# A change to a kernel

A Trainium2 kernel in raw Bass. Each change is traced through the code before it is run; then its result is given, and at the end why.

## The kernel

This version passes the check below. Parts that the changes do not touch are left out, as marked.

~~~python
from contextlib import ExitStack
import numpy as np
import concourse.bass as bass
from concourse import mybir
F32 = mybir.dt.float32
BF16 = mybir.dt.bfloat16
I32 = mybir.dt.int32
I16 = mybir.dt.int16
ALU = mybir.AluOpType
ACT = mybir.ActivationFunctionType
AX = mybir.AxisListType
P = 128
TILES = 5
EDGES = P * TILES
WIN = 32
WIN_BITS = 5
PARTS = 3
PICK = PARTS * WIN
TERMS = 6
SLOTS = 4
AHEAD = SLOTS - 1
PAIR = 2
GB = 7
LB = 2
STRIDE = 12
SLACK = 8
LATE = 16384
EPS = 1e-5
START = SLOTS
NUMBERS = 6
PREP = 12
BEYOND_STEPS = 9
def gnn_kernel(nc, x, src_t, dst_t, dst, eattr_t, w_node, w_node_t, w_e1, b_e1, w_e2, b_e2,
               wa1, ba1, wa2, ba2, bias, ln_g, ln_b, ident, ones, window_row, part_mask, ones_bf, first_node, out):
    N, C = x.shape
    L = w_node.shape[0]
    E = dst.shape[0]
    S = E // EDGES
    ROUNDS = S // SLOTS
    T = E // P
    BLOCKS = -(-N // P)
    GROUPS = BLOCKS // GB
    LGROUPS = BLOCKS // LB
    ROWS = LB * P
    LATEST = latest(S, N)
    LOOPED = len(looped(S, N))
    NPAD = BLOCKS * P
    FULL = N // P
    REST = N - FULL * P
    assert S * EDGES == E and S == ROUNDS * SLOTS + 1 and S % 5 == 0 and GROUPS * GB == BLOCKS
    assert GROUPS % 2 == 0 and BLOCKS % LB == 0 and ROUNDS * SLOTS % STRIDE == 0 and N + LATE < 1 << 15
    assert REST > 0 and WIN == 1 << WIN_BITS
    SP_ROWS = S // 5
    COPIES = S + AHEAD
    AFTER = list(range(LOOPED, LGROUPS))
    TURNS = [LGROUPS - len(AFTER) // 2, len(AFTER) // 2]
    A = eattr_t.shape[0]
    MSG = TILES * 3 * C
    ACC = max(NPAD, 8200 + T)
    HALF = ACC // 2
    ATTR = TERMS * A
    K = PICK + ATTR + PARTS
    BOTTOM = slice(PICK, P)
    SPLIT = 625 if (A * E // P) % 625 == 0 else A * E // P // 15
    SPLITS = A * E // P // SPLIT
    BLANK = BLOCKS // (SPLITS - 1)
    assert SPLITS * SPLIT * P == A * E and SPLITS % 2 == 1 and BLANK * (SPLITS - 1) == BLOCKS and 6 * SPLIT <= SLOTS * MSG and K <= P and PICK % 32 == 0
    ctx = ExitStack()
    with ctx:
        sb = lambda name, shape, dt=F32: ctx.enter_context(nc.sbuf_tensor(name, shape, dt))
        ps = lambda name, shape: ctx.enter_context(nc.psum_tensor(name, shape, F32))
        sem = lambda name: ctx.enter_context(nc.semaphore(name))
        dram = lambda name, shape, dt=F32: nc.dram_tensor(name, shape, dt, kind="Internal").ap()
        table = dram("gather_table", [2 * NPAD, 2 * C])
        ptable = dram("p_table", [L * NPAD, PARTS, C], BF16)
        attr_d = dram("attr_parts", [PARTS, A * E], BF16)
        rel_d = dram("dst_minus_base", [S, EDGES], I16)
        number_d = dram("supertile_numbers", [NUMBERS, S])
        acc = sb("acc", [P, ACC])
        h = sb("h", [P, BLOCKS, C])
        src_all = sb("src_all", [P, T + AHEAD * TILES], I32)
        rel_all = sb("rel_all", [P, T])
        base_i = sb("base_i", [1, S], I32)
        add_base = sb("add_base", [1, S + AHEAD], I32)
        start_i = sb("start_i", [1, S], I32)
# ... lines 86 to 109 left out
        msg = [msg_all[:, k * MSG:(k + 1) * MSG].rearrange("p (j f) -> p j f", j=TILES)
               for k in range(SLOTS)]
        rel_ring = sb("rel_ring", [PICK, SLOTS * EDGES], I16)
        rel = [rel_ring[:, k * EDGES:(k + 1) * EDGES] for k in range(SLOTS)]
        left_ring = sb("left_ring", [P, SLOTS * EDGES], BF16)
        left = [left_ring[:, k * EDGES:(k + 1) * EDGES] for k in range(SLOTS)]
        right = sb("right", [P, SLOTS, 2 * C], BF16)
        ain = msg_all[:, 0:2 * SPLIT].rearrange("p (u n) -> p u n", u=2)
        alow = msg_all[:, 2 * SPLIT:3 * SPLIT]
        apart = msg_all[:, 3 * SPLIT:6 * SPLIT].bitcast(BF16).rearrange("p (u t n) -> p u t n", u=2, t=PARTS)
        z = sb("z", [P, TILES, C])
        zw = sb("zw", [P, TILES, C])
        logit = sb("logit", [P, 2, TILES])
        a = sb("a", [P, 2, TILES])
# ... lines 124 to 173 left out
        s_gat = [sem(f"gathered{k}") for k in range(SLOTS)]
# ... lines 175 to 184 left out
        s_sc = sem("messages_summed")
# ... lines 186 to 203 left out
        s_lw = [sem(f"new_tables_written{u}") for u in range(2)]
        s_xg = [sem(f"x_group_landed{u}") for u in range(2)]
        s_o = sem("output_group_ready")
        s_out = [sem(f"output_written{u}") for u in range(2)]
        s_blank = sem("odd_layers_table_blank")
        s_src = sem("src_landed")
        s_lp = [sem(f"new_p_table_written{u}") for u in range(2)]
        s_cur = sem(
"layer_constants_ready")
        block = ctx.enter_context(nc.Block())
        W_DMAS = 16 * (9 + 3 * L)
        LOADS = 16 * (2 + PARTS)
        PAIR_LOADS = 16 * (1 + PAIR + PARTS)
        IN_DMAS = 4 + SLOTS + 2 + 2 * TERMS + PARTS
        ASTEPS, BSTEPS, TSTEPS = 4, 5, 5
        LSTEPS = 5
        def done(l, s):
            return l * S + s + (START + 1)
        def freed(l, s, ring):
            return l * S + s + (START + 1 - ring)
        def uses(l, i, k):
            return l * (ROUNDS + (k == 0)) + i
        def pair_landed(l, i, k):
            p = k // PAIR
            whole = ROUNDS * PAIR_LOADS + (LOADS if p == 0 else 0)
            alone = isinstance(i, int) and i == ROUNDS
            return l * whole + i * PAIR_LOADS + (LOADS if alone else PAIR_LOADS)
        def mark(eng):
            eng.sem_inc(s_mark, 1)
        def supertiles(eng, stages, nodes=(), between=None):
            last = S - 1 + max((lag for lag, _ in stages), default=0)
            def rounds(i, first):
                for k in range(SLOTS):
                    for lag, body in stages:
                        body(i + (k - lag) // SLOTS, i * SLOTS + (k - lag), (k - lag) % SLOTS)
                    if first is not None:
                        g, r = first
                        for at, body in nodes:
                            if at == r * SLOTS + k:
                                body(g - LATEST, 0, g - LATEST, g * STRIDE - 1)
            for n in [*range(SLOTS)]:
                for lag, body in stages:
                    if n >= lag:
                        body(0, n - lag, n - lag)
            per = STRIDE // SLOTS
            plain = min(LATEST * per, ROUNDS) if nodes else ROUNDS
            with eng.Fori(1, plain) as i:
                rounds(i, None)
            if nodes and LOOPED:
                with eng.Fori(LATEST, LATEST + LOOPED - 1) as g:
                    for r in range(per):
                        rounds(g * per + r, (g, r))
                for r in range(per):
                    rounds((LATEST + LOOPED - 1) * per + r, (LATEST + LOOPED - 1, r))
            for n in range(ROUNDS * SLOTS, last + 1):
                for lag, body in stages:
                    if n - lag < S:
                        body((n - lag) // SLOTS, n - lag, (n - lag) % SLOTS)
            if between is not None:
                between()
            turns = sorted((STRIDE * (e // 2 * 2) + at + e % 2, e, order) for e in range(len(AFTER))
                           for order, (at, _) in enumerate(nodes))
            for _, e, order in turns:
                nodes[order][1](AFTER[e], e % 2, e // 2 + (LOOPED if e % 2 == 0 else 0), S - 1)
        def first_groups(eng, *stages):
            last = GROUPS - 1 + max(lag for lag, _ in stages)
            peel = -(-max(lag for lag, _ in stages) // 2) * 2
# ... lines 271 to 282 left out
        def first_transpose_bank(u):
            return (upd_ps, out_ps)[u]
        def group_done(l, q):
            return l * LGROUPS + q + 2
        def group_freed(l, q, u):
            return l * LGROUPS + q + (1 - u)
        def composite(l):
            return upd_ps[0:C, l // 2, (l % 2) * 2 * C:(l % 2 + 1) * 2 * C]
        def update_bank(u):
            return (upd_ps, out_ps)[u][:, 0, :]
        def transpose_bank(u):
            return (upd_ps, out_ps)[u][0:C, 1, 0:ROWS]
        def acc_group(q):
            return acc[:, bass.ds(q * ROWS, ROWS)]
        def h_group(q):
            return h[:, bass.ds(q * LB, LB), :]
        def beyond_total(eng):
            return eng.value_load(total_i[0:1, 0:1], min_val=0, max_val=S * BLOCKS * (P // WIN))
        def beyond(eng, l, body, total=None, after=None):
            mark(eng)
            if total is None:
                total = beyond_total(eng)
            with eng.If(total > 0):
                with eng.Fori(0, S) as s:
                    more = eng.value_load(more_i[0:1, bass.ds(s, 1)], min_val=0, max_val=BLOCKS * (P // WIN))
                    with eng.If(more > 0):
                        first = eng.value_load(first_i[0:1, bass.ds(s, 1)], min_val=0,
                                               max_val=S * BLOCKS * (P // WIN))
                        with eng.Fori(0, more) as v:
                            body(s, v, l * total + first + v)
                        eng.nop()
                    eng.nop()
                if after is not None:
                    after()
                eng.nop()
            eng.nop()
        rel_row = rel_d.rearrange("(o s) n -> o (s n)", o=1)
        attr_rows = attr_d.rearrange("t (a e) -> (t a) e", a=A)
        def edge_loads(eng, s, k, many, landed):
            width = many * EDGES
            ring = slice(k * EDGES, k * EDGES + width)
            eng.dma_start(rel_ring[:, ring], rel_row[:, bass.ds(s * EDGES, width)].to_broadcast([PICK, width])).then_inc(landed, 16)
            at = PICK
            for parts in range(PARTS, 0, -1):
                eng.dma_start(left_ring[at:at + parts * A, ring],
                              attr_rows[0:parts * A, bass.ds(s * EDGES, width)]).then_inc(landed, 16)
                at += parts * A
        def tab_view():
            return zr_ps[:, :, :].rearrange("p b (u f) -> p (b u) f", u=2)
        def zr_tile(par, j): return zr_ps[:, 2 * par + j // 4, (j % 4) * 2 * C:(j % 4 + 1) * 2 * C]
        def zr_all(par): return zr_ps[:, 2 * par:2 * par + 2, :].rearrange("p b (j f) -> p (b j) f", j=4)
        def z_part(par): return zr_all(par)[:, 0:TILES, 0:C]
        def r_part(par): return zr_all(par)[:, 0:TILES, C:2 * C]
        def dst_flat(): return acc[0:SP_ROWS, 0:5 * EDGES].bitcast(I32)
        def st_rel(): return acc[0:SP_ROWS, 3200:3200 + 5 * EDGES // 2].bitcast(I16)
        def number(r): return acc[0:SP_ROWS, 4800:4800 + NUMBERS * 5].rearrange("p (r n) -> p r n", n=5)[:, r, :]
        def numbers(): return acc[0:SP_ROWS, 4800:4800 + NUMBERS * 5].rearrange("p (r n) -> p r n", n=5)
        def st_base(): return acc[0:SP_ROWS, 4840:4845]
        def st_top(): return acc[0:SP_ROWS, 4845:4850]
        def st_first(): return acc[0:SP_ROWS, 4850:4855]
        def st_next(): return acc[0:SP_ROWS, 4855:4860]
        def off_all(): return acc[:, 5000:5000 + S]
        def number_row(r): return acc[0:1, 5640 + (r - 2) * S:5640 + (r - 1) * S]
        def dst_cols(): return acc[:, 8200:8200 + T].bitcast(I32)
        wa2_c, bias_c, g_c, b_c = (cur[:, n * C:(n + 1) * C] for n in range(4))
        ba2_c, floor_c, row_c = (cur[:, 4 * C + n:4 * C + n + 1] for n in range(3))
        @block.sync
        def _(sp):
            flat_in = eattr_t.rearrange("a e -> (a e)").rearrange("(p n) -> p n", p=P)
            flat_out = attr_d.rearrange("t (p n) -> p t n", p=P)
            sp.dma_start(dst_flat(), dst.rearrange("(p n) -> p n", p=SP_ROWS)).then_inc(s_dst, 16)
            sp.dma_start(st_first(), first_node.rearrange("(p n) -> p n", p=SP_ROWS)).then_inc(s_dst, 16)
            for u in range(2):
                sp.dma_start(ain[:, u, :], flat_in[:, u * SPLIT:(u + 1) * SPLIT]).then_inc(s_ai[u], 16)
# ... lines 357 to 360 left out
            for k in range(SLOTS):
                sp.dma_start(left[k][PICK + ATTR:K, :], ones_bf[0:PARTS, :]).then_inc(s_in, 16)
            sp.dma_start(pidx[:, :], window_row).then_inc(s_in, 16)
            def split_io(c, u, more, piece):
                sp.wait_ge(s_as_, 4 * c + 5)
                mark(sp)
                sp.dma_start(flat_out[:, :, bass.ds(c * SPLIT, SPLIT)], apart[:, u, :, :]).then_inc(s_ao[u], 16)
                if more:
                    sp.dma_start(ain[:, u, :], flat_in[:, bass.ds(c * SPLIT + 2 * SPLIT, SPLIT)]).then_inc(s_ai[u], 16)
                if piece:
                    sp.dma_start(table[bass.ds(NPAD + c * BLANK * P, BLANK * P)].rearrange("(b p) f -> p b f", p=P),
                                 zeros[:, 0:2 * C].unsqueeze(1).to_broadcast([P, BLANK, 2 * C])).then_inc(s_blank, 16)
            split_io(0, 0, True, True)
            sp.dma_start(src_all[:, 0:T], src_t).then_inc(s_src, 16)
            sp.wait_ge(s_base_w, 32)
            sp.dma_start(off_all(), number_d[0].partition_broadcast(P)).then_inc(s_base_r, 16)
            sp.dma_start(start_off[:, :], number_d[1].partition_broadcast(P)).then_inc(s_base_r, 16)
            sp.dma_start(acc[0:1, 5640:5640 + (NUMBERS - 2) * S], number_d[2:NUMBERS].rearrange("r n -> (r n)").unsqueeze(0)).then_inc(s_base_r, 16)
            split_io(1, 1, True, True)
            with sp.Fori(1, SPLITS // 2 - 1) as c2:
                for u in range(2):
# ... lines 382 to 384 left out
            split_io(SPLITS - 1, 0, False, False)
            for u in range(2):
                sp.wait_ge(s_ao[u], 16 * ((SPLITS + 1 - u) // 2) + 16)
            for u in range(2):
                sp.wait_ge(s_tw[u], GROUPS * 16 + 32)
            sp.wait_ge(s_prep, PREP)
            with sp.Fori(0, L) as l:
                for u in range(2):
                    sp.wait_ge(s_lp[u], l * TURNS[u] * 16 + 16)
                sp.wait_ge(s_acc, done(l, -1))
                mark(sp)
                def load_right(k, p_row, landed):
                    sp.dma_start(right[0:PICK, k, 0:C], ptable[bass.ds(p_row, WIN)].rearrange("n t c -> (n t) c")).then_inc(landed, 16)
                def window(s, v, c):
                    node = sp.value_load(start_i[0:1, bass.ds(s, 1)], min_val=0, max_val=N + WIN)
                    sp.wait_ge(s_bs, c * BEYOND_STEPS + 1)
                    row_ = nc.s_assert_within(node + v * WIN + l * NPAD, 0, L * NPAD - WIN)
                    edge_loads(sp, s, 0, 1, s_bd)
                    load_right(0, row_, s_bd)
# ... lines 404 to 406 left out
                round_rows = []
                def step(i, s, k):
                    alone = isinstance(i, int) and i == ROUNDS
                    if k % PAIR:
                        return
                    if k == 0:
                        _, bases = nc.values_load_multi_w_load_instructions(
                            base_i[0:1, bass.ds(s, 1 if alone else SLOTS)], engines=[mybir.EngineType.SP],
                            min_val=0, max_val=N - 1)
                        round_rows[:] = [nc.s_assert_within(base + l * NPAD, 0, L * NPAD - WIN) for base in bases]
                    width = 1 if alone else PAIR
                    sp.wait_ge(s_zr, freed(l, s + width - 1, SLOTS))
                    for n in range(width):
                        load_right(k + n, round_rows[k + n], s_ld[k // PAIR])
                supertiles(sp, [(0, step)])
            for u in range(2):
                sp.wait_ge(s_out[u], 16 + 16 * TURNS[u] + (16 if (len(AFTER) - 1) % 2 == u else 0))
        @block.gpsimd
        def _(pool):
            pool.memset(wraw[:, :, :], 0.0)
            pool.memset(wn[:, :, :], 0.0)
# ... lines 428 to 432 left out
            pool.memset(eps_c[:, :], EPS)
            for l in range(L):
                pool.memset(every[:, l, 4 * C + 1:4 * C + 2], 0.0 if l < L - 1 else -3.0e38)
                pool.memset(every[:, l, 4 * C + 2:4 * C + 3], float(l % 2 * NPAD))
            for l in range(L + 1):
                pool.memset(table_row[:, l:l + 1], float(l % 2 * NPAD))
            pool.iota(iota_w[:, :], pattern=[[1, WIN]], base=0, channel_multiplier=0,
                      allow_small_or_imprecise_dtypes=True).then_inc(s_const, 1)
            for u in range(2):
                pool.sem_inc(s_ao[u], 16)
                pool.sem_inc(s_tw[u], 32)
            pool.sem_inc(s_as_, 1)
            def split(out_parts, whole, low, chain, n):
                pool.tensor_copy(out_parts(0), whole).then_inc(chain, 1)
                pool.wait_ge(chain, n + 1)
                pool.tensor_tensor(low, whole, out_parts(0), ALU.subtract).then_inc(chain, 1)
                pool.wait_ge(chain, n + 2)
                mark(pool)
                pool.tensor_copy(out_parts(1), low).then_inc(chain, 1)
                pool.wait_ge(chain, n + 3)
                pool.tensor_tensor(out_parts(2), low, out_parts(1), ALU.subtract).then_inc(chain, 1)
            def split_chunk(c, i, u):
                pool.wait_ge(s_ai[u], 16 * i + 16)
                pool.wait_ge(s_ao[u], 16 * i + 16)
                pool.wait_ge(s_as_, 4 * c + 1)
                mark(pool)
                split(lambda t: apart[:, u, t, :], ain[:, u, :], alow[:, :], s_as_, 4 * c + 1)
# ... lines 460 to 470 left out
                pool.wait_ge(s_tw[u], GROUPS * 16 + 32)
            total = beyond_total(pool)
            with pool.Fori(0, L) as l:
                for u in range(2):
                    pool.wait_ge(s_lw[u], l * TURNS[u] * 16 + 16)
                mark(pool)
                def gather(k, landed, at=None):
                    at = k if at is None else at
                    for j in range(TILES):
                        pool.indirect_dma_start(
                            out=msg[k][:, j, 0:2 * C], out_offset=None, in_=table,
                            in_offset=bass.IndirectOffsetOnAxis(ap=idx[:, at, j:j + 1], axis=0)).then_inc(landed, 16)
                def window(s, v, c):
                    pool.wait_ge(s_bs, c * BEYOND_STEPS + 2)
                    mark(pool)
                    gather(0, s_bg, SLOTS)
                    pool.wait_ge(s_bg, 16 * TILES)
                    mark(pool)
                    pool.inc_swdge_sem([s_bg], [16 * TILES], mode="sub")
                    pool.sem_inc(s_br, 1)
                def beyond_done():
                    pool.wait_ge(s_bi, l + 1)
                beyond(pool, l, window, total, beyond_done)
                def step(i, s, k):
                    pool.wait_ge(s_idx, l * COPIES + s + 1)
                    pool.wait_ge(s_sc, freed(l, s, SLOTS))
                    mark(pool)
                    gather(k, s_gat[k])
                supertiles(pool, [(0, step)])
        @block.scalar
        def _(act):
            act.dma_start(mask[:, :], part_mask).then_inc(s_in, 16)
            act.dma_start(idn[:, :], ident).then_inc(s_in, 16)
            act.dma_start(hT[C:C + 1, 0, :], ones[0:1, 0:GB * P]).then_inc(s_in, 16)
            act.dma_start(hT[C:C + 1, 1, :], ones[0:1, 0:GB * P]).then_inc(s_in, 16)
            act.wait_ge(s_const, 1)
            for t in range(TERMS):
                rows = slice(PICK + t * A, PICK + (t + 1) * A)
                act.dma_start(wraw[rows, :, 0:C], wa1[:, 2 * C:2 * C + A, :].rearrange("l a c -> a l c")).then_inc(s_in, 16)
                act.dma_start(wraw[rows, :, C:2 * C], w_e1.rearrange("l a c -> a l c")).then_inc(s_in, 16)
            for t in range(PARTS):
# ... lines 512 to 524 left out
            for l in range(L):
                at = (l - 1) % L
                act.dma_start(wn[0:C, at, C:2 * C], w_node[l]).then_inc(s_w, 16)
                act.dma_start(wn[C:C + 1, at, 0:C], ba1[l:l + 1]).then_inc(s_w, 16)
                act.dma_start(wn[C:C + 1, at, C:2 * C], b_e2[l:l + 1]).then_inc(s_w, 16)
            act.wait_ge(s_fl, 10)
            act.dma_start(number_d.rearrange("r (p n) -> p r n", p=SP_ROWS), numbers()).then_inc(s_base_w, 16)
# ... lines 532 to 537 left out
            def first_hT(q, i, u):
                act.wait_ge(s_tr, q + 1)
                act.copy(hT[0:C, u, 0:512], first_transpose_bank(u)[0:C, 0, :])
                act.copy(hT[0:C, u, 512:GB * P], first_transpose_bank(u)[0:C, 1, 0:GB * P - 512]).then_inc(s_ht, 1)
            def first_root(q, i, u):
                act.wait_ge(s_ln0v, q + 1)
                act.activation(st[:, 2, :], st[:, 1, :], ACT.Sqrt, bias=eps_c[:, :], scale=1.0 / C).then_inc(s_ln0r, 1)
            def first_stage(q, i, u):
                act.wait_ge(s_ln0, (q + 1) * LSTEPS + 1)
                act.copy(hs[:, u, :, :], h[:, bass.ds(q * GB, GB), :]).then_inc(s_hs, 1)
            def first_rows(q, i, u):
                act.wait_ge(s_tab, q + 1)
                act.wait_ge(s_tw[u], i * 32 + 32)
                act.copy(tabs[:, u, :, :], tab_view()[:, 0:GB, 0:3 * C]).then_inc(s_tabs, 1)
            def first_store(q, i, u):
                rows = lambda t: t[bass.ds(q * (GB * P), GB * P)].rearrange("(b p) f -> p b f", p=P)
                act.wait_ge(s_pp, q * 4 + 5)
                act.dma_start(rows(table), tabs[:, u, :, 0:2 * C]).then_inc(s_tw[u], 16)
                act.dma_start(rows(ptable.rearrange("n t c -> n (t c)")),
                              pparts[:, u, :, :, :].rearrange("p b t c -> p b (t c)")).then_inc(s_tw[u], 16)
# ... lines 558 to 565 left out
            def index_rows(k, s, row):
                return act.activation(idx[:, k, :], src_all[:, bass.ds(s * TILES, TILES)], ACT.Identity, bias=row)
            def first_indices(l):
                for k in range(AHEAD):
                    index_rows(k, k, table_row[:, bass.ds(l, 1)]).then_inc(s_idx, 1)
            first_indices(0)
            with act.Fori(0, L) as l:
                act.wait_ge(s_acc, done(l, -1))
                act.wait_ge(s_cur, l + 1)
                def window(s, v, c):
                    act.wait_ge(s_bs, c * BEYOND_STEPS + 1)
                    index_rows(SLOTS, s, row_c).then_inc(s_bs, 1)
                    act.wait_ge(s_bs, c * BEYOND_STEPS + 4)
                    act.activation(msg[0][:, :, 2 * C:3 * C], r_part(0), ACT.Relu).then_inc(s_bs, 1)
                    act.wait_ge(s_bs, c * BEYOND_STEPS + 6)
                    act.activation(a[:, 0, :], logit[:, 0, :], ACT.Sigmoid, bias=ba2_c).then_inc(s_bs, 1)
                beyond(act, l, window)
                act.wait_ge(s_bi, l + 1)
                def lay_out(i, s, k):
                    act.wait_ge(s_zsum, freed(l, s, SLOTS))
                    index_rows(k, s, row_c).then_inc(s_idx, 1)
                def next_indices():
                    act.wait_ge(s_zsum, done(l, S - 1))
                    mark(act)
                    first_indices(l + 1)
                def pair_loads(s, k, many):
                    edge_loads(act, s, k, many, s_ld[k // PAIR])
                for k in range(0, SLOTS, PAIR):
                    pair_loads(k, k, PAIR)
                def next_pair(i, s, k):
                    ahead = SLOTS - 1
                    if k % PAIR == PAIR - 1 and not (isinstance(s, int) and s + ahead >= S):
                        many = 1 if isinstance(s, int) and s + ahead == S - 1 else PAIR
                        pair_loads(s + ahead, (k + ahead) % SLOTS, many)
                def take_r(i, s, k):
                    act.wait_ge(s_zr, done(l, s))
                    act.wait_ge(s_sc, freed(l, s, SLOTS))
                    act.activation(msg[k][:, :, 2 * C:3 * C], r_part(k % 2), ACT.Relu).then_inc(s_r, 1)
                def attention(i, s, k):
                    act.wait_ge(s_log, done(l, s))
                    act.wait_ge(s_ahot, freed(l, s, 2))
                    act.activation(a[:, k % 2, :], logit[:, k % 2, :], ACT.Sigmoid, bias=ba2_c).then_inc(s_a, 1)
                def indices(i, s, k):
                    n = k + AHEAD
                    lay_out(i + n // SLOTS, s + AHEAD, n % SLOTS)
                def stage_acc(q, u, v, s):
                    act.wait_ge(s_acc, done(l, s))
                    act.wait_ge(s_up, group_freed(l, q, u))
                    act.copy(accs[:, u, :], acc_group(q)).then_inc(s_as, 1)
                def load_x(q, u, v, s):
                    with act.If(l > L - 2):
                        act.wait_ge(s_o, q + (1 - u))
                        if isinstance(q, int) and q == LGROUPS - 1:
                            act.dma_start(xg[:, u, 0, :], x[FULL * P - P:FULL * P, :]).then_inc(s_xg[u], 16)
                            act.dma_start(xg[0:REST, u, 1, :], x[FULL * P:N, :]).then_inc(s_xg[u], 16)
                        else:
                            act.dma_start(xg[:, u, :, :], x[bass.ds(q * ROWS, ROWS)].rearrange("(b p) c -> p b c", p=P)).then_inc(s_xg[u], 16)
                    act.nop()
                def root(q, u, v, s):
                    act.wait_ge(s_var, l * LGROUPS + q + 1)
                    act.activation(pst[:, u, 2, :], pst[:, u, 1, :], ACT.Sqrt, bias=eps_c[:, :], scale=1.0 / C).then_inc(s_root, 1)
                def stage_h(q, u, v, s):
                    with act.If(l < L - 1):
                        act.wait_ge(s_ub, (l * LGROUPS + q + 1) * BSTEPS + 1)
                        act.wait_ge(s_ltr, group_freed(l, q, u))
                        act.copy(hs[:, u, 0:LB, :], h_group(q)).then_inc(s_lhs, 1)
                    act.nop()
                def take_hT(q, u, v, s):
                    with act.If(l < L - 1):
                        act.wait_ge(s_ltr, group_done(l, q))
                        act.wait_ge(s_ltp, group_freed(l, q, u))
                        act.copy(hT[0:C, u, 0:ROWS], transpose_bank(u)).then_inc(s_lht, 1)
                    act.nop()
# ... lines 639 to 674 left out
            def first_transposes(q, i, u):
                pe.wait_ge(s_hs, q + 1)
                mark(pe)
                for j in range(GB):
                    t = pe.transpose(first_transpose_bank(u)[0:C, j // 4, (j % 4) * P:(j % 4 + 1) * P], hs[:, u, j, :], idn[:, :])
                t.then_inc(s_tr, 1)
            def first_product(q, i, u):
                pe.wait_ge(s_ht, q + 1)
                pe.wait_ge(s_tabs, q + 1)
                for j in range(GB):
                    t = pe.matmul(tab_view()[:, j, 0:3 * C], hT[:, u, j * P:(j + 1) * P], wn[:, L - 1, :],
                                  start=True, stop=True)
                t.then_inc(s_tab, 1)
# ... lines 688 to 693 left out
                def zr_product(par, k):
                    for j in range(TILES):
                        t = pe.matmul(zr_tile(par, j), left[k][0:K, j * P:(j + 1) * P], right[0:K, k, :],
                                      start=True, stop=True)
                    return t
                def message_sum(par, k):
                    for j in range(TILES):
                        t = pe.matmul(out_ps[:, par, 0:WIN], msg[k][:, j, C:3 * C], ahot[:, par, j, :],
                                      start=(j == 0), stop=(j == TILES - 1))
                    return t
                def window(s, v, c):
                    pe.wait_ge(s_bs, c * BEYOND_STEPS + 3)
                    zr_product(0, 0).then_inc(s_bs, 1)
                    pe.wait_ge(s_bs, c * BEYOND_STEPS + 8)
                    message_sum(0, 0).then_inc(s_bs, 1)
                beyond(pe, l, window)
                pe.wait_ge(s_bi, l + 1)
                def products(i, s, k):
                    pe.wait_ge(s_ld[k // PAIR], pair_landed(l, i, k))
                    pe.wait_ge(s_pick, done(l, s))
                    pe.wait_ge(s_zsum, freed(l, s, 2))
                    pe.wait_ge(s_r, freed(l, s, 2))
                    zr_product(k % 2, k).then_inc(s_zr, 1)
                def sums(i, s, k):
                    pe.wait_ge(s_ahot, done(l, s))
                    pe.wait_ge(s_r, done(l, s))
                    pe.wait_ge(s_acc, freed(l, s, 2))
                    message_sum(k % 2, k).then_inc(s_sc, 1)
                def update_product(q, u, v, s):
                    pe.wait_ge(s_as, group_done(l, q))
                    for j in range(LB):
                        t = pe.matmul(update_bank(u)[:, j * C:(j + 1) * C], accs[:, u, j * P:(j + 1) * P],
                                      wo[:, bass.ds(l, 1), :], start=True, stop=True)
                    t.then_inc(s_up, 1)
# ... lines 728 to 743 left out
        def _(dve):
# ... lines 745 to 779 left out
            def squares(raw, sq, mid, stats, width, chain, n):
                dve.tensor_reduce(stats[:, 0, :], raw, axis=AX.X, op=ALU.add).then_inc(chain, 1)
                dve.wait_ge(chain, n + 1)
                dve.scalar_tensor_tensor(mid, stats[:, 0, :].unsqueeze(2).to_broadcast([P, width, C]), -1.0 / C,
                                         raw, ALU.mult, ALU.add).then_inc(chain, 1)
                dve.wait_ge(chain, n + 2)
                dve.tensor_tensor(sq, mid, mid, ALU.mult).then_inc(chain, 1)
                dve.wait_ge(chain, n + 3)
                return dve.tensor_reduce(stats[:, 1, :], sq, axis=AX.X, op=ALU.add)
# ... lines 789 to 803 left out
            def first_centre(q, i, u):
                n = q * LSTEPS + 1
                dve.wait_ge(s_ln0, n)
                squares(h[:, bass.ds(q * GB, GB), :], o1[:, :, :], o2[:, :, :], st, GB, s_ln0, n).then_inc(s_ln0v, 1)
            def first_h(q, i, u):
                n = q * LSTEPS + 1
                dve.wait_ge(s_ln0r, q + 1)
                dve.reciprocal(st[:, 3, :], st[:, 2, :]).then_inc(s_ln0, 1)
                dve.wait_ge(s_ln0, n + 4)
                dve.scalar_tensor_tensor(h[:, bass.ds(q * GB, GB), :], o2[:, :, :], 0.0,
                                         st[:, 3, :].unsqueeze(2).to_broadcast([P, GB, C]),
                                         ALU.max, ALU.mult).then_inc(s_ln0, 1)
            def p_parts(part, whole, low, chain, n):
                dve.wait_ge(chain, n)
                dve.tensor_copy(part(0), whole).then_inc(chain, 1)
                dve.wait_ge(chain, n + 1)
                dve.tensor_tensor(low, whole, part(0), ALU.subtract).then_inc(chain, 1)
                dve.wait_ge(chain, n + 2)
                dve.tensor_copy(part(1), low).then_inc(chain, 1)
                dve.wait_ge(chain, n + 3)
                dve.tensor_tensor(part(2), low, part(1), ALU.subtract).then_inc(chain, 1)
            def first_parts(q, i, u):
                dve.wait_ge(s_tabs, q + 2)
                p_parts(lambda t: pparts[:, u, :, t, :], tabs[:, u, :, 2 * C:3 * C], plow[:, :, :], s_pp, q * 4 + 1)
# ... lines 828 to 854 left out
            with dve.Fori(0, L) as l:
# ... lines 856 to 861 left out
                def window(s, v, c):
                    node = dve.value_load(start_i[0:1, bass.ds(s, 1)], min_val=0, max_val=N + WIN)
                    at = c * BEYOND_STEPS + 1
                    dve.wait_ge(s_bs, at + 1)
                    dve.wait_ge(s_bd, (c + 1) * LOADS)
                    dve.tensor_copy(woff[:, :], start_off[:, bass.ds(s, 1)])
# ... lines 868 to 877 left out
                    dve.tensor_tensor(hot[:, 0, :, :], iota_w[:, :].unsqueeze(1).to_broadcast([P, TILES, WIN]),
                                      drel[:, :].unsqueeze(2).to_broadcast([P, TILES, WIN]), ALU.is_equal).then_inc(s_bs, 1)
                    dve.wait_ge(s_bs, at + 4)
                    dve.wait_ge(s_br, c + 1)
                    dve.tensor_tensor(z[:, :, :], z_part(0), msg[0][:, :, 0:C], ALU.add)
# ... lines 883 to 886 left out
                    dve.tensor_reduce(logit[:, 0, :], zw[:, :, :], axis=AX.X, op=ALU.add).then_inc(s_bs, 1)
                    dve.wait_ge(s_bs, at + 6)
                    dve.tensor_tensor(ahot[:, 0, :, :], hot[:, 0, :, :],
                                      a[:, 0, :].unsqueeze(2).to_broadcast([P, TILES, WIN]), ALU.mult).then_inc(s_bs, 1)
                    dve.wait_ge(s_bs, at + 8)
                    row = nc.s_assert_within(node + v * WIN, 0, N - 1)
                    win = acc[:, bass.ds(row, WIN)]
                    dve.tensor_tensor(win, win, out_ps[:, 0, 0:WIN], ALU.add).then_inc(s_bs, 1)
                beyond(dve, l, window)
                dve.drain().then_inc(s_bi, 1)
                def window_pick(i, s, k):
                    dve.wait_ge(s_ld[k // PAIR], pair_landed(l, i, k))
                    dve.tensor_scalar(left[k][0:PICK, :], rel[k][:, :], pidx[0:PICK, :], None, ALU.is_equal).then_inc(s_pick, 1)
                def z_sum(i, s, k):
                    dve.wait_ge(s_r, done(l, s))
                    dve.wait_ge(s_gat[k], (uses(l, i, k) + 1) * (16 * TILES))
                    dve.tensor_tensor(z[:, :, :], z_part(k % 2), msg[k][:, :, 0:C], ALU.add).then_inc(s_zsum, 1)
                def edge_hot(i, s, k):
                    dve.wait_ge(s_ahot, freed(l, s, 2))
                    dve.tensor_tensor(hot[:, k % 2, :, :], iota_w[:, :].unsqueeze(1).to_broadcast([P, TILES, WIN]),
                                      rel_all[:, bass.ds(s * TILES, TILES)].unsqueeze(2).to_broadcast([P, TILES, WIN]),
                                      ALU.is_equal).then_inc(s_hot, 1)
                def z_weighted(i, s, k):
                    dve.wait_ge(s_zsum, done(l, s))
                    dve.wait_ge(s_log, freed(l, s, 1))
                    dve.scalar_tensor_tensor(zw[:, :, :], z[:, :, :], 0.0,
                                             wa2_c.unsqueeze(1).to_broadcast([P, TILES, C]),
                                             ALU.max, ALU.mult).then_inc(s_zw, 1)
                def logits(i, s, k):
                    dve.wait_ge(s_zw, done(l, s))
                    dve.tensor_reduce(logit[:, k % 2, :], zw[:, :, :], axis=AX.X, op=ALU.add).then_inc(s_log, 1)
                def hot_times_a(i, s, k):
                    dve.wait_ge(s_a, done(l, s))
                    dve.wait_ge(s_hot, done(l, s))
                    dve.tensor_tensor(ahot[:, k % 2, :, :], hot[:, k % 2, :, :],
                                      a[:, k % 2, :].unsqueeze(2).to_broadcast([P, TILES, WIN]), ALU.mult).then_inc(s_ahot, 1)
                round_bases = []
                def add(i, s, k):
                    alone = isinstance(s, int) and s == 0
                    if (k + 3) % SLOTS == 0 or alone:
                        _, bases = nc.values_load_multi_w_load_instructions(
                            add_base[0:1, bass.ds(s + AHEAD, 1 if alone else SLOTS)],
                            engines=[mybir.EngineType.DVE], min_val=0, max_val=N - 1)
                        round_bases[:] = bases
                    base = round_bases[0 if alone else (k + 3) % SLOTS]
                    dve.wait_ge(s_sc, done(l, s))
                    dve.wait_ge(s_acc, freed(l, s, 1))
                    win = acc[:, bass.ds(base, WIN)]
                    dve.tensor_tensor(win, win, out_ps[:, k % 2, 0:WIN], ALU.add).then_inc(s_acc, 1)
                gain = lambda t: t.unsqueeze(1).to_broadcast([P, LB, C])
                def centre(q, u, v, s):
                    dve.wait_ge(s_as, group_done(l, q))
                    dve.tensor_copy(acc_group(q), zeros[:, :]).then_inc(s_clear, 1)
                    dve.wait_ge(s_up, group_done(l, q))
                    dve.wait_ge(s_ub, (l * LGROUPS + q - u) * BSTEPS + 1)
                    n = (l * LGROUPS + q) * ASTEPS + 1
                    dve.wait_ge(s_ua, n)
                    dve.tensor_tensor(p1[:, u, :, :], update_bank(u)[:, 0:LB * C].rearrange("p (b c) -> p b c", c=C),
                                      gain(bias_c), ALU.add).then_inc(s_ua, 1)
                    dve.wait_ge(s_ua, n + 1)
                    squares(p1[:, u, :, :], p1[:, u, :, :], p2[:, u, :, :], pst[:, u, :, :], LB, s_ua, n + 1).then_inc(s_var, 1)
# ... lines 948 to 981 left out
def latest(supertiles, nodes):
    behind = 1
    while any(supertiles * (q + 1) * LB * P / nodes + SLACK > STRIDE * (q + behind)
              for q in looped(supertiles, nodes, behind)):
        behind += 1
    return behind
def looped(supertiles, nodes, behind=None):
    behind = behind or latest(supertiles, nodes)
    strides = (supertiles - 1) // STRIDE
    return range(max(0, min(strides - behind, -(-nodes // (LB * P)) - 1)))
def first_node(supertiles, nodes):
    behind, count = latest(supertiles, nodes), len(looped(supertiles, nodes))
    taken = np.clip(np.arange(supertiles) // STRIDE - behind + 1, 0, count)
    return (taken * LB * P).astype(np.float32)
_WEIGHTS = ["W_node", "W_e1", "b_e1", "W_e2", "b_e2", "Wa1", "ba1", "Wa2", "ba2", "bias", "ln_g", "ln_b"]
def part_mask(attrs):
    part = [j for j in range(PARTS) for _ in range((PARTS - j) * attrs)] + list(range(PARTS))
    m = np.zeros((P, PARTS), np.float32)
    m[np.arange(PICK, PICK + len(part)), part] = 1.0
    return m
def laid_out(inputs):
    keep = np.ascontiguousarray
    src, dst = np.asarray(inputs["src"]), np.asarray(inputs["dst"])
# ... lines 1005 to 1016 left out
        "ident_dram": np.eye(P, dtype=np.float32),
        "ones_dram": np.ones((1, GB * P), np.float32),
        "window_row_dram": (np.arange(P) // PARTS).astype(np.float32).reshape(P, 1),
        "part_mask_dram": part_mask(3),
        "ones_bf_dram": np.ones((PARTS, EDGES), mybir.dt.np(BF16)),
        "first_node_dram": first_node(dst.size // EDGES, inputs["x"].shape[0]),
    }
def kernel(**inputs):
    import concourse.bacc as _bacc
    from concourse.bass_utils import run_bass_kernel_spmd as _run
    arrays = laid_out(inputs)
    nc = _bacc.Bacc("TRN2", target_bir_lowering=False, num_devices=1)
    args = [nc.dram_tensor(k, a.shape, mybir.dt.from_np(a.dtype), kind="ExternalInput").ap() for k, a in arrays.items()]
    out = nc.dram_tensor("out_dram", arrays["x_dram"].shape, F32, kind="ExternalOutput").ap()
    gnn_kernel(nc, *args, out)
    return _run(nc, [arrays], core_ids=[0]).results[0]["out_dram"]
~~~

## The check

Each version is built for the chip and then run in the instruction-level simulator with its race detector on. The run must end, and the outputs must be finite and agree with the reference within bounds. A version can fail by a data race, a semaphore race, a deadlock, NaN or inf, wrong values, a read of memory that it has not written, or a refusal by the build. The simulator fills memory that was never written with NaN and refuses most reads of bytes that still belong to an earlier tile.

## Change 1, to the kernel above

~~~diff
--- before.py
+++ after.py
@@ -4,6 +4,7 @@
 from concourse import mybir
 F32 = mybir.dt.float32
 BF16 = mybir.dt.bfloat16
+U8 = mybir.dt.uint8
 I32 = mybir.dt.int32
 I16 = mybir.dt.int16
 ALU = mybir.AluOpType
@@ -30,13 +31,18 @@
 NUMBERS = 6
 PREP = 12
 BEYOND_STEPS = 9
+LOADED = 8
+STEP_ROWS = 16
+ROW_BYTES = 512
 def gnn_kernel(nc, x, src_t, dst_t, dst, eattr_t, w_node, w_node_t, w_e1, b_e1, w_e2, b_e2,
-               wa1, ba1, wa2, ba2, bias, ln_g, ln_b, ident, ones, window_row, part_mask, ones_bf, first_node, out):
+               wa1, ba1, wa2, ba2, bias, ln_g, ln_b, ident, ones, window_row, part_mask, ones_bf, first_node, src, out):
     N, C = x.shape
     L = w_node.shape[0]
     E = dst.shape[0]
     S = E // EDGES
     ROUNDS = S // SLOTS
+    PERIODS = ROUNDS * SLOTS // STRIDE
+    TURN = STRIDE // SLOTS
     T = E // P
     BLOCKS = -(-N // P)
     GROUPS = BLOCKS // GB
@@ -49,6 +55,7 @@
     REST = N - FULL * P
     assert S * EDGES == E and S == ROUNDS * SLOTS + 1 and S % 5 == 0 and GROUPS * GB == BLOCKS
     assert GROUPS % 2 == 0 and BLOCKS % LB == 0 and ROUNDS * SLOTS % STRIDE == 0 and N + LATE < 1 << 15
+    assert PERIODS == LATEST + LOOPED and LATEST > 1 and STEP_ROWS % LOADED == 0 and P // STEP_ROWS < STRIDE - 1 and ROW_BYTES == 8 * C
     assert REST > 0 and WIN == 1 << WIN_BITS
     SP_ROWS = S // 5
     COPIES = S + AHEAD
@@ -76,6 +83,7 @@
         attr_d = dram("attr_parts", [PARTS, A * E], BF16)
         rel_d = dram("dst_minus_base", [S, EDGES], I16)
         number_d = dram("supertile_numbers", [NUMBERS, S])
+        row_d = dram("single_row_offsets", [2, PERIODS + 1, P], I32)
         acc = sb("acc", [P, ACC])
         h = sb("h", [P, BLOCKS, C])
         src_all = sb("src_all", [P, T + AHEAD * TILES], I32)
@@ -114,6 +122,11 @@
         left_ring = sb("left_ring", [P, SLOTS * EDGES], BF16)
         left = [left_ring[:, k * EDGES:(k + 1) * EDGES] for k in range(SLOTS)]
         right = sb("right", [P, SLOTS, 2 * C], BF16)
+        staged = sb("staged", [P, 2 * C])
+        row_at = sb("row_at", [1, P], I32)
+        row_src = sb("row_src", [PERIODS + 1, P], I32)
+        row_off = sb("row_off", [PERIODS + 1, 2, P], I32)
+        half_byte = sb("half_byte", [P, 2])
         ain = msg_all[:, 0:2 * SPLIT].rearrange("p (u n) -> p u n", u=2)
         alow = msg_all[:, 2 * SPLIT:3 * SPLIT]
         apart = msg_all[:, 3 * SPLIT:6 * SPLIT].bitcast(BF16).rearrange("p (u t n) -> p u t n", u=2, t=PARTS)
@@ -208,6 +221,12 @@
         s_blank = sem("odd_layers_table_blank")
         s_src = sem("src_landed")
         s_lp = [sem(f"new_p_table_written{u}") for u in range(2)]
+        s_rsrc = sem("single_row_sources_landed")
+        s_roff = sem("single_row_offsets_made")
+        s_rofd = sem("single_row_offsets_written")
+        s_at = sem("single_row_offsets_landed")
+        s_one = sem("single_rows_landed")
+        s_tile = sem("single_row_tile_landed")
         s_cur = sem(
 "layer_constants_ready")
         block = ctx.enter_context(nc.Block())
@@ -230,34 +249,42 @@
             return l * whole + i * PAIR_LOADS + (LOADS if alone else PAIR_LOADS)
         def mark(eng):
             eng.sem_inc(s_mark, 1)
+        turn = []
+        def fetched(l, g, r):
+            own = STRIDE // SLOTS * 16 * TILES - 16
+            return l * (PERIODS * own) + g * own + (r + 1) * (16 * TILES) - (16 if r == TURN - 1 else 0)
         def supertiles(eng, stages, nodes=(), between=None):
             last = S - 1 + max((lag for lag, _ in stages), default=0)
-            def rounds(i, first):
+            def rounds(g, r, first):
+                i = g * TURN + r
                 for k in range(SLOTS):
                     for lag, body in stages:
+                        back = (k - lag) // SLOTS
+                        turn[:] = (g, r + back) if r + back >= 0 else (g - 1, r + back + TURN)
                         body(i + (k - lag) // SLOTS, i * SLOTS + (k - lag), (k - lag) % SLOTS)
-                    if first is not None:
-                        g, r = first
+                    if first:
                         for at, body in nodes:
                             if at == r * SLOTS + k:
                                 body(g - LATEST, 0, g - LATEST, g * STRIDE - 1)
             for n in [*range(SLOTS)]:
                 for lag, body in stages:
                     if n >= lag:
+                        turn[:] = (0, 0)
                         body(0, n - lag, n - lag)
-            per = STRIDE // SLOTS
-            plain = min(LATEST * per, ROUNDS) if nodes else ROUNDS
-            with eng.Fori(1, plain) as i:
-                rounds(i, None)
-            if nodes and LOOPED:
-                with eng.Fori(LATEST, LATEST + LOOPED - 1) as g:
-                    for r in range(per):
-                        rounds(g * per + r, (g, r))
-                for r in range(per):
-                    rounds((LATEST + LOOPED - 1) * per + r, (LATEST + LOOPED - 1, r))
+            for r in range(1, TURN):
+                rounds(0, r, False)
+            with eng.Fori(1, LATEST) as g:
+                for r in range(TURN):
+                    rounds(g, r, False)
+            with eng.Fori(LATEST, LATEST + LOOPED - 1) as g:
+                for r in range(TURN):
+                    rounds(g, r, True)
+            for r in range(TURN):
+                rounds(LATEST + LOOPED - 1, r, True)
             for n in range(ROUNDS * SLOTS, last + 1):
                 for lag, body in stages:
                     if n - lag < S:
+                        turn[:] = divmod((n - lag) // SLOTS, TURN)
                         body((n - lag) // SLOTS, n - lag, (n - lag) % SLOTS)
             if between is not None:
                 between()
@@ -372,6 +399,9 @@
                                  zeros[:, 0:2 * C].unsqueeze(1).to_broadcast([P, BLANK, 2 * C])).then_inc(s_blank, 16)
             split_io(0, 0, True, True)
             sp.dma_start(src_all[:, 0:T], src_t).then_inc(s_src, 16)
+            handed = src[0:PERIODS * STRIDE * EDGES].rearrange("(g m n) -> g m n", g=PERIODS, n=EDGES)[:, STRIDE - 1, EDGES - P:EDGES]
+            sp.dma_start(row_src[0:PERIODS, :], handed).then_inc(s_rsrc, 16)
+            sp.dma_start(row_src[PERIODS:PERIODS + 1, :], handed[0:1, :]).then_inc(s_rsrc, 16)
             sp.wait_ge(s_base_w, 32)
             sp.dma_start(off_all(), number_d[0].partition_broadcast(P)).then_inc(s_base_r, 16)
             sp.dma_start(start_off[:, :], number_d[1].partition_broadcast(P)).then_inc(s_base_r, 16)
@@ -388,9 +418,14 @@
             for u in range(2):
                 sp.wait_ge(s_tw[u], GROUPS * 16 + 32)
             sp.wait_ge(s_prep, PREP)
+            sp.wait_ge(s_rofd, 16)
+            mark(sp)
+            bytes_ = table.rearrange("n f -> (n f)").bitcast(U8).unsqueeze(0)
+            sp.sem_inc(s_tile, 16)
             with sp.Fori(0, L) as l:
                 for u in range(2):
                     sp.wait_ge(s_lp[u], l * TURNS[u] * 16 + 16)
+                    sp.wait_ge(s_lw[u], l * TURNS[u] * 16 + 16)
                 sp.wait_ge(s_acc, done(l, -1))
                 mark(sp)
                 def load_right(k, p_row, landed):
@@ -418,7 +453,35 @@
                     sp.wait_ge(s_zr, freed(l, s + width - 1, SLOTS))
                     for n in range(width):
                         load_right(k + n, round_rows[k + n], s_ld[k // PAIR])
-                supertiles(sp, [(0, step)])
+                def offsets(g):
+                    sp.dma_start(row_at[:, :], row_d[bass.ds(l & 1, 1), bass.ds(g, 1), :].rearrange("o g p -> (o g) p")).then_inc(s_at, 16)
+                def single_rows(g, n):
+                    if n == 0:
+                        sp.wait_ge(s_at, (l * (PERIODS + 1) + g) * 16 + 16)
+                        sp.wait_ge(s_tile, (l * PERIODS + g) * 16 + 16)
+                    for at in range(n * STEP_ROWS, (n + 1) * STEP_ROWS, LOADED):
+                        _, offs = nc.values_load_multi_w_load_instructions(
+                            row_at[0:1, at:at + LOADED], engines=[mybir.EngineType.SP], min_val=0,
+                            max_val=(2 * NPAD - 1) * ROW_BYTES,
+                            skip_runtime_bounds_check_because="the sources are nodes, as in the indices of the gathers")
+                        for j, off in enumerate(offs):
+                            sp.dma_start(staged[at + j:at + j + 1, :].bitcast(U8),
+                                         bytes_[:, bass.ds(off, ROW_BYTES)]).then_inc(s_one, 16)
+                def hand_over(g, s):
+                    sp.wait_ge(s_one, (l * PERIODS + g + 1) * (16 * P))
+                    sp.wait_ge(s_sc, freed(l, s, SLOTS))
+                    mark(sp)
+                    sp.dma_start(msg[SLOTS - 1][:, TILES - 1, 0:2 * C], staged[:, :]).then_inc(s_tile, 16)
+                offsets(0)
+                with sp.Fori(0, PERIODS) as g:
+                    for n in range(STRIDE):
+                        step(g * TURN + n // SLOTS, g * STRIDE + n, n % SLOTS)
+                        if n < P // STEP_ROWS:
+                            single_rows(g, n)
+                        if n == P // STEP_ROWS:
+                            offsets(g + 1)
+                    hand_over(g, g * STRIDE + STRIDE - 1)
+                step(ROUNDS, S - 1, 0)
             for u in range(2):
                 sp.wait_ge(s_out[u], 16 + 16 * TURNS[u] + (16 if (len(AFTER) - 1) % 2 == u else 0))
         @block.gpsimd
@@ -436,6 +499,8 @@
                 pool.memset(every[:, l, 4 * C + 2:4 * C + 3], float(l % 2 * NPAD))
             for l in range(L + 1):
                 pool.memset(table_row[:, l:l + 1], float(l % 2 * NPAD))
+            for half in range(2):
+                pool.memset(half_byte[:, half:half + 1], float(half * NPAD * ROW_BYTES))
             pool.iota(iota_w[:, :], pattern=[[1, WIN]], base=0, channel_multiplier=0,
                       allow_small_or_imprecise_dtypes=True).then_inc(s_const, 1)
             for u in range(2):
@@ -474,9 +539,9 @@
                 for u in range(2):
                     pool.wait_ge(s_lw[u], l * TURNS[u] * 16 + 16)
                 mark(pool)
-                def gather(k, landed, at=None):
+                def gather(k, landed, at=None, tiles=TILES):
                     at = k if at is None else at
-                    for j in range(TILES):
+                    for j in range(tiles):
                         pool.indirect_dma_start(
                             out=msg[k][:, j, 0:2 * C], out_offset=None, in_=table,
                             in_offset=bass.IndirectOffsetOnAxis(ap=idx[:, at, j:j + 1], axis=0)).then_inc(landed, 16)
@@ -491,12 +556,15 @@
                 def beyond_done():
                     pool.wait_ge(s_bi, l + 1)
                 beyond(pool, l, window, total, beyond_done)
-                def step(i, s, k):
+                def step(s, k, tiles):
                     pool.wait_ge(s_idx, l * COPIES + s + 1)
                     pool.wait_ge(s_sc, freed(l, s, SLOTS))
                     mark(pool)
-                    gather(k, s_gat[k])
-                supertiles(pool, [(0, step)])
+                    gather(k, s_gat[k], tiles=tiles)
+                with pool.Fori(0, PERIODS) as g:
+                    for n in range(STRIDE):
+                        step(g * STRIDE + n, n % SLOTS, TILES - 1 if n == STRIDE - 1 else TILES)
+                step(S - 1, 0, TILES)
         @block.scalar
         def _(act):
             act.dma_start(mask[:, :], part_mask).then_inc(s_in, 16)
@@ -569,6 +637,12 @@
                 for k in range(AHEAD):
                     index_rows(k, k, table_row[:, bass.ds(l, 1)]).then_inc(s_idx, 1)
             first_indices(0)
+            act.wait_ge(s_rsrc, 32)
+            for half in range(2):
+                act.activation(row_off[:, half, :], row_src[:, :], ACT.Identity, bias=half_byte[0:PERIODS + 1, half:half + 1],
+                               scale=float(ROW_BYTES)).then_inc(s_roff, 1)
+            act.wait_ge(s_roff, 2)
+            act.dma_start(row_d.rearrange("h g p -> g h p"), row_off[:, :, :]).then_inc(s_rofd, 16)
             with act.Fori(0, L) as l:
                 act.wait_ge(s_acc, done(l, -1))
                 act.wait_ge(s_cur, l + 1)
@@ -899,7 +973,13 @@
                     dve.tensor_scalar(left[k][0:PICK, :], rel[k][:, :], pidx[0:PICK, :], None, ALU.is_equal).then_inc(s_pick, 1)
                 def z_sum(i, s, k):
                     dve.wait_ge(s_r, done(l, s))
-                    dve.wait_ge(s_gat[k], (uses(l, i, k) + 1) * (16 * TILES))
+                    if k == SLOTS - 1:
+                        g, r = turn
+                        dve.wait_ge(s_gat[k], fetched(l, g, r))
+                        if r == TURN - 1:
+                            dve.wait_ge(s_tile, (l * PERIODS + g) * 16 + 32)
+                    else:
+                        dve.wait_ge(s_gat[k], (uses(l, i, k) + 1) * (16 * TILES))
                     dve.tensor_tensor(z[:, :, :], z_part(k % 2), msg[k][:, :, 0:C], ALU.add).then_inc(s_zsum, 1)
                 def edge_hot(i, s, k):
                     dve.wait_ge(s_ahot, freed(l, s, 2))
@@ -1020,6 +1100,7 @@
         "part_mask_dram": part_mask(3),
         "ones_bf_dram": np.ones((PARTS, EDGES), mybir.dt.np(BF16)),
         "first_node_dram": first_node(dst.size // EDGES, inputs["x"].shape[0]),
+        "src_dram": keep(src),
     }
 def kernel(**inputs):
     import concourse.bacc as _bacc
~~~

### Trace

**Step 1, the hunks in order.**
- Constants: `U8`, `LOADED = 8`, `STEP_ROWS = 16`, `ROW_BYTES = 512`.
- Signature takes `src`; `PERIODS` and `TURN` added, plus an assert.
- New DRAM `row_d [2, PERIODS+1, P]`.
- New SBUF `staged`, `row_at`, `row_src`, `row_off`, `half_byte`.
- New semaphores `s_rsrc`, `s_roff`, `s_rofd`, `s_at`, `s_one`, `s_tile`.
- `turn`, `fetched`, and `supertiles` regrouped by period.
- SP: loads `row_src`; waits `s_rofd` and `s_lw`; `offsets`, `single_rows`, `hand_over`; own period loop.
- Pool: memsets `half_byte`; four gathers instead of five in each twelfth supertile.
- ACT: makes `row_off` and writes `row_d`.
- DVE: `z_sum` waits `fetched` and `s_tile` for slot 3.
- Host: `src_dram`.

**Step 2, sizes.** `ROW_BYTES == 8 * C` gives C = 64. The asserts on S and SPLIT fit S = 625, and N = 12500 fits the block asserts (98 blocks, NPAD = 12544). These dimensions are inferred, since setup is not printed. Then ROUNDS = 156, PERIODS = 52, TURN = 3. In `latest`, behind = 4 fails at q = 47 (58.4 > 48), and 5 holds (57.6 < 60). So LATEST = 5, LOOPED = 47, and 5 + 47 = 52 satisfies the new assert. `row_src` takes 53 partitions.

**Step 3, does the regrouping skip or repeat a supertile?** The peel covers n = 0..3, `rounds(0, r)` r = 1, 2, then g = 1..4, g = 5..50 and g = 51: rounds 1..155. Nodes run for g = 5..51 as before. At r = 0 with back = -1, `turn` becomes (g-1, 2). The tail item s = 623 gives divmod(155, 3) = (51, 2). Coverage is complete.

**Step 4, `s_gat[3]`.** One period raises it by 80 + 80 + 64 = 224. `own` = 240 - 16 = 224, and `fetched(l, g, 2)` adds 240 - 16. At l = 0, g = 0 the waits are 80, 160, 224; at g = 51 the last is 11648 = 52·224. These match Pool's `TILES - 1 if n == STRIDE - 1`.

**Step 5, are the offsets exact?** ACT computes in fp32. The highest byte offset is 25087·512 = 12,844,544, below 2^24, and every value is a multiple of 512. The half offset is 6,422,528. The memset of `half_byte` precedes the `iota` that raises `s_const`, on which ACT waits. `row_src` has `act.wait_ge(s_rsrc, 32)` for both DMAs, and the row DMA waits `s_roff` 2. SP waits `s_rofd` 16 before reading `row_d`. All first reads have a writer.

**Step 6, does the tile hold the right edges?** `handed` takes edges (12g+11)·640 + 512..639, which is tile 4. `zr_product` uses columns `j * P:(j + 1) * P` of the same edge-ordered rows, so partition p agrees. `laid_out` is partly left out, so the dtype and order of `src` are not judged.

**Step 7, the table.** Rows are 2·64 fp32 = 512 bytes. The half is `l & 1`, matching `l % 2 * NPAD`. SP waits both `s_tw` first and both `s_lw` per layer, at Pool's values. A later overwrite of this half follows `s_one`, then `hand_over`, then `s_tile` and DVE, so the reads are finished.

**Step 8, `staged` and `msg[3]`.** Eight steps of 16 rows fill 128 partitions. `hand_over` waits `s_one` ≥ 2048(l·52+g+1), every increment issued so far. Refill waits `s_tile`: 16 at g = 0, 32 at g = 1. The write to `msg[3][:, 4, 0:128]` waits `s_sc` for supertile s-4, and DVE waits `(l * PERIODS + g) * 16 + 32`. Pool writes only tiles 0..3 there. No overlap is left. At l = 0, g = 31 the `s_one` count reaches 65,536; the Trainium skill does not say where a semaphore's range ends.

**Step 9, can SP block a supertile that frees it?** `hand_over(g, 12g+11)` waits for sum 12g+7. Right tables through 12g+11 are already issued. `add` reloads bases where `(k + 3) % SLOTS == 0`, consistent with lag 3, so sum 12g+7 precedes any need for table 12g+12. The exact PE and DVE stage lists are left out; the printed lines show no cycle.

**Step 10, `row_at` inside a layer.** `offsets(0)` is issued and `single_rows(0, 0)` waits 16 at l = 0. At n = 8 `offsets(1)` is issued after all 128 offsets were loaded into registers and used. At g = 1 the wait is 32. Only one offset DMA is open, and it is awaited before the next one. Inside the loop the pair is ordered.

**Step 11, `row_at` across layers.** At g = 51, n = 8, `offsets(g + 1)` issues a DMA of row 52 into `row_at`. It is number 53 of layer 0 and raises `s_at` to 848. The period has no further `single_rows`. What does SP wait on before the next write? `hand_over` waits `s_one` and `s_sc`; `step(ROUNDS, S - 1, 0)` waits `s_zr`; the layer top waits `s_lp`, `s_lw`, `s_acc`, and after `beyond` comes `s_bi`. A beyond window adds `s_bs`. None is raised by the offset DMA, and no other printed engine waits on `s_at`.

Then layer 1's `offsets(0)` issues another DMA into the same 512 bytes. Its wait, `(l * (PERIODS + 1) + g) * 16 + 16` = 864, stands in `single_rows`, after both are issued. It proves both landed but gives no order between the writes.

**Step 12, could the shared SP queue close it?** The Trainium skill's page "DMA: Bandwidth & Descriptors" says that a DMA started later on the same engine and queue may write before an earlier one has written, and that the author's ordering is the full completion semaphore. Later DMAs awaited by others give strong order only for the SDMA engines that they share. If row 52 (layer 0's half) landed last, layer 1's first handed tile would read the wrong table half. The long time between the issues is not an edge.

**Step 13, remaining places.** The SBUF growth is about 2.5 KiB. `src_dram` is last in `arrays`, matching `src, out`. Every new compute operand is in SBUF, and the U8 row copies match at 512 bytes.

**Step 14, forecast.** Counts, offsets and the handover hold. The likely open pair is the unused prefetch at g = 51 against the next layer's `offsets(0)`, two writes to `row_at` with no wait on `s_at` between them. The forecast is a data race. The doubt is whether the detector takes DMAs of one queue as ordered.

Verdict before the run: it fails with a data race (chance of passing: 42 in 100).

### Result

The version failed with a semaphore race.

~~~text
SemaphoreRace: The program ends on core 0 but no engine of the core is ordered after these semaphore increments. Wait for each on core 0 before the program ends (a plain Pool drain also waits for Pool's own DMAs):
  semaphore $180 single_row_offsets_landed: SP (I-976) (incremented it to 2544)
~~~

## Why change 1 failed

Another version passed the same check. Against the failing version:

~~~diff
--- before.py
+++ after.py
@@ -459,6 +459,7 @@
                     if n == 0:
                         sp.wait_ge(s_at, (l * (PERIODS + 1) + g) * 16 + 16)
                         sp.wait_ge(s_tile, (l * PERIODS + g) * 16 + 16)
+                        mark(sp)
                     for at in range(n * STEP_ROWS, (n + 1) * STEP_ROWS, LOADED):
                         _, offs = nc.values_load_multi_w_load_instructions(
                             row_at[0:1, at:at + LOADED], engines=[mybir.EngineType.SP], min_val=0,
@@ -482,6 +483,8 @@
                             offsets(g + 1)
                     hand_over(g, g * STRIDE + STRIDE - 1)
                 step(ROUNDS, S - 1, 0)
+                sp.wait_ge(s_at, (l + 1) * ((PERIODS + 1) * 16))
+                mark(sp)
             for u in range(2):
                 sp.wait_ge(s_out[u], 16 + 16 * TURNS[u] + (16 if (len(AFTER) - 1) % 2 == u else 0))
         @block.gpsimd
~~~

The last layer ends with a DMA completion that nothing awaits. In the period loop, `offsets(g + 1)` runs at `n == P // STEP_ROWS`, also at the last period, so each layer issues PERIODS + 1 offset DMAs. With the trace's PERIODS = 52 that is 53 · 16 = 848 on `s_at` per layer, and the message's 2544 is 3 · 848: the last prefetch of layer 2.

The highest wait, `(l * (PERIODS + 1) + g) * 16 + 16` at l = 2, g = 51, is (106 + 51) · 16 + 16 = 2528. No printed line waits for more, and the tail waits only on `s_out`. The rule comes from the message: some engine must be ordered after each such DMA increment before the program ends.

The repair's `sp.wait_ge(s_at, (l + 1) * ((PERIODS + 1) * 16))` asks for 848, 1696 and 2544. It is a real completion wait, so it cures the fault. It also orders each layer's unused prefetch before the next layer's `offsets(0)`. The added `mark(sp)` calls do not supply the missing wait.

The trace in hindsight. Step 11 found the right DMA, number 53 of a layer, and that no wait for it comes before the next write to `row_at`. It then followed it only into the next layer. Nobody followed the same DMA out of layer 2, where no next `offsets(0)` and no 864-style wait exists. The printed tail, `sp.wait_ge(s_out[u], ...)`, and the largest `s_at` wait, 2528 against 2544 raised, show it.

Step 12 called the two writes to `row_at` unordered. Step 14 turned that into a forecast of what the detector reports, although it named the doubt about one queue. The run reported only the end.

The `s_one` count of 65,536 in step 8 is right and also stands in the passing version. The other counts rechecked, including 864 and 11648, hold.

To carry over. When a loop prefetches one item past its last use, compare the total raised on the semaphore with the highest wait, both at the outer loop's turn and at the end of the program.
